# A change to a kernel

A Trainium2 kernel in raw Bass for eight cores. Each change is traced through the code before it is run; then its result is given, and at the end why.

## The inputs

The reference program's inputs, by name, type and shape, before any split over the cores:

~~~text
x: float32 [4, 128, 1024]
ctx_2048: float32 [4, 2048, 1024]
mask_BxSxS2_ff0: float32 [4, 128, 2048]
L0_xattn_Wq: float32 [1024, 1024]
L0_xattn_bq: float32 [1024]
L0_xattn_Wk: float32 [1024, 1024]
L0_xattn_bk: float32 [1024]
L0_xattn_Wv: float32 [1024, 1024]
L0_xattn_bv: float32 [1024]
L0_attn_Wq: float32 [1024, 1024]
L0_attn_Wk: float32 [1024, 1024]
L0_attn_Wv: float32 [1024, 1024]
L0_attn_Wo: float32 [1024, 1024]
L0_attn_rms_w: float32 [1024]
L0_ffn_w_gate: float32 [4096, 1024]
L0_ffn_w_up: float32 [4096, 1024]
L0_ffn_w_down: float32 [1024, 4096]
L0_ffn_ln_weight: float32 [4096]
~~~

## The kernel

This version passes the check below. Parts that the changes do not touch are left out, as marked.

~~~python
import math
from contextlib import ExitStack
import numpy as np
import concourse.bass as bass
from concourse import mybir
ALU = mybir.AluOpType
ACT = mybir.ActivationFunctionType
F32 = mybir.dt.float32
BF16 = mybir.dt.bfloat16
FP8 = mybir.dt.float8e4
I16 = mybir.dt.int16
AX = mybir.AxisListType
CORES = 8
NB = 4
P = 128
OWN = NB * P // CORES
E = 1024
EB = E // P
# ... lines 19 to 21 left out
BT = 512 // P
VT = KO // P
I = 4096
IH = I // 2
IC = IH // 512
NH = 16
HD = E // NH
# ... lines 29 to 33 left out
ULK = 3 * EB + VT
ULQ, ULV, UWO = ULK + 8, ULK + 16, ULK + 24
UNITS = ULK + 32
LOADS = [*UC[0:2], *UQ, *UC[2:4], *UK[0:4], *UC[4:8], *UK[4:8], *UC[8:12], *UV[0:4], *UC[12:], *UV[4:8], *range(ULK, UNITS)]
R, RL = 8, 4
# ... lines 39 to 48 left out
SLOT, TURN, LAST = ring_slots()
# ... lines 50 to 59 left out
ROUNDED = {"exp": 2, "keys": (4, 5, 6, 8), "merged": 12, "maximum": 15, "context": NG, "values": UP + 10,
           "decay": UP + 9, "scores": UP + 15, "norm": UP + 15, "output": DOWN,
           "hidden": DOWN + 3}
TERNARY = {"keys": (3, 4, 5, 7), "merged": 9, "maximum": 12, "context": NG, "values": UP + 8,
           "decay": UP + 8, "scores": UP + 10, "output": DOWN, "exp": 2, "hidden": DOWN + 2}
# ... lines 65 to 72 left out
def dma_order():
    before = list(zip(GATE_BEFORE + UP_BEFORE + DOWN_BEFORE, FFN_ORDER))
    order = []
    for n in range(UNITS + 1):
        order += [("f", f) for b, f in before if b == n]
        order += [("a", k) for k in LOADS[n:n + 1]]
    return order
ORDER = dma_order()
MASK_AFTER = (UC[3], UC[3], UC[7], UC[11])
def rounds_on_act(r):
# ... lines 83 to 89 stand in the diff
        def at(name, kib, shape, dt):
            return nc.alloc_sbuf_tensor_at(name, shape, dt, offset=base + int(kib * KIB))
        def f_room(f):
# ... lines 93 to 98 left out
        raw = [at(f"ffn_raw{f}", f_room(f), [P, 2048], F32) for f in range(NF)]
        w16 = [at(f"w16_{f}", f_room(f), [P, 2, 2048], I16)[:, :, 0:1024] for f in range(NF)]
        tern = [at(f"tern{f}", f_room(f - f % NG + f % NG // 4) + (2, 6, 0, 4)[f % 4], [P, 2, 1024], FP8) for f in range(DOWN)]
        tern += [at(f"tern{f}", f_room(f), [P, 2, 2048], BF16)[:, :, 0:1024] for f in range(DOWN, NF)]
        ring = [at(f"ring{s}", 128 + 4 * s, [P, 1024], F32) for s in range(R)]
        keysT = at("keysT", 188, [P, EB, 512], F32)
        x = at("x", 160, [P, E], F32)
        xT = at("xT", 164, [P, EB, P], F32)
        vnew = at("vnew", 32, [P, E], F32)
        stage = at("stage", 172, [P, E], F32)
        ktok = at("ktok", 172, [P, E], F32)
        qT = at("qT", 176, [P, EB, P], F32)
        pT = at("pT", 180, [P, BT, P], F32)
        junk = at("junk", 186, [P, 2048], FP8)
# ... lines 113 to 130 stand in the diff
        xqT = at("xqT", 184, [P, EB, OWN], BF16)
        hq16 = at("hq16", 24, [P, IH], I16)
        hqb = at("hqb", 28, [P, IH], BF16)
        hqT = at("hqT", 160, [P, IH // P, P], BF16)
        at_small = [204 * KIB]
        def small(name, shape, dt=F32):
            n = int(np.prod(shape[1:])) * (2 if dt in (BF16, I16) else 4)
            t = at(name, at_small[0] / KIB, shape, dt)
            at_small[0] += (n + 31) // 32 * 32
            return t
        ident = small("ident", [P, P])
# ... lines 142 to 155 stand in the diff
        rsum = small("rsum", [P, KB])
# ... lines 157 to 178 stand in the diff
            return ps[0:rows, b:b + 2, :].rearrange("p b c -> p (b c)")
        def sem(name):
            return es.enter_context(nc.semaphore(name))
        x_landed = sem("x_landed")
        ident_landed = sem("ident_landed")
# ... lines 184 to 186 left out
        rot_landed = sem("rot_landed")
        decay_landed = sem("decay_landed")
        wrms_landed = sem("wrms_landed")
        lnw_landed = sem("lnw_landed")
        ring_landed = [sem(f"ring_landed{s}") for s in range(R)]
        ffn_landed = [sem(f"ffn_landed{s}") for s in range(NG)]
        out_landed = sem("out_landed")
# ... lines 194 to 199 stand in the diff
        unit_used = sem("unit_used")
        tx_done = sem("tx_done")
        tq_done = sem("tq_done")
# ... lines 203 to 206 left out
        own_done = sem("own_done")
# ... lines 208 to 211 left out
        to_done = sem("to_done")
# ... lines 213 to 227 left out
        exp_done = sem("exp_done")
        alpha_done = sem("alpha_done")
        pT_ready = sem("pT_ready")
# ... lines 231 to 237 stand in the diff
        lqT_done = sem("lqT_done")
        v_act, v_dve = sem("v_act"), sem("v_dve")
        a_evac = sem("a_evac")
# ... lines 241 to 248 stand in the diff
        abs_act, abs_dve = sem("abs_act"), sem("abs_dve")
        tot_ready = sem("tot_ready")
        scales = sem("scales")
# ... lines 252 to 263 left out
        y_done = sem("y_done")
        def wait_unit(eng, k):
            eng.wait_ge(ring_landed[SLOT[k]], 16 * TURN[k])
# ... lines 267 to 272 left out
        def _(sp):
            sp.dma_start(x[:], x_in).then_inc(x_landed, 16)
            sp.dma_start(ident[:], ident_in).then_inc(ident_landed, 16)
            def source(k):
                for first, units in enumerate((UQ, UK, UV)):
                    if k in units:
                        return wx[EB * first + units.index(k)]
                return ctx[UC.index(k)] if k < ULK else wl[k - ULK]
            for kind, n in ORDER:
                if kind == "a":
                    if LAST[n] is not None:
                        sp.wait_ge(unit_used, LAST[n] + 1)
                    sp.dma_start(ring[SLOT[n]][:], source(n)).then_inc(ring_landed[SLOT[n]], 16)
                else:
                    m, u = divmod(n, NG)
                    if m == 1 and u < 2:
                        sp.wait_ge(scores_done, KB)
                    elif m == 1 and u < FIRST_UP + 1:
                        sp.wait_ge(pv_done, 1)
                    elif m == 1:
                        sp.wait_ge(ternary, u + 1)
                    elif m == 2 and u < OVER_UP:
                        sp.wait_ge(ternary, UP + FIRST_UP + u + 1)
                    elif m == 2 and u < OVER_UP + 2:
                        sp.wait_ge(unit_used, UNITS)
                    elif m == 2:
                        sp.wait_ge(gate_done, u - OVER_UP - 1)
                    sp.dma_start(raw[n][:], wf[n]).then_inc(ffn_landed[n % NG], 16)
                if (kind, n) == ("a", UQ[-1]):
                    sp.dma_start(bias[:], bqk).then_inc(bias_landed, 16)
                for b, mark in enumerate(MASK_AFTER):
                    if (kind, n) == ("a", mark):
                        if b >= 2:
                            sp.wait_ge(pt_done, b - 1)
                        sp.dma_start(sc[:, b % 2, :], mask[:, 512 * b:512 * b + 512]).then_inc(mask_landed[b % 2], 16)
                if (kind, n) == ("a", UV[-1]):
# ... lines 309 to 322 stand in the diff
            nc.gpsimd.memset(ones[:], 1.0).then_inc(consts_made, 1)
# ... lines 324 to 333 stand in the diff
                    pool.wait_ge(rstd_ready, n)
                nc.gpsimd.tensor_scalar(vpe[:], v, scale, eps, ALU.mult, ALU.add).then_inc(pchain, 1)
                pool.wait_ge(pchain, n + 2)
                nc.gpsimd.tensor_tensor(rstd[:, n:n + 1], vpe[:], mhalf[:], ALU.pow).then_inc(rstd_ready, 1)
        @block.scalar
        def _(act):
            done = {"abs": 0, "round": 0, "sums": 0}
# ... lines 341 to 345 left out
            def sum_abs(upto):
                for f in FFN_ORDER[done["abs"]:upto]:
                    if sums_on_act(f):
                        wait_ffn(act, f)
                        done["sums"] += 1
                        junk_free(abs_act, done["sums"])
                        nc.scalar.activation(junk[:], raw[f][:], ACT.Abs, accum_out=absacc[:, f:f + 1],
                                             saturate=False).then_inc(abs_act, 1)
                done["abs"] = max(done["abs"], upto)
            def round_weights(upto):
                for r in range(done["round"], upto):
# ... lines 357 to 360 left out
                    nc.scalar.activation(w16[r], raw[r][:].rearrange("p (h c) -> p h c", h=2), ACT.Copy, scale=wscale[:, m:m + 1]).then_inc(round_act, 1)
                done["round"] = max(done["round"], upto)
            def take_tokens(n):
                act.wait_ge(tx_done, 2 * n + 1)
                nc.scalar.copy(xT[:, 0:4, :].rearrange("p c t -> p (c t)"), ps[:, 4, :]).then_inc(xT_act, 1)
            def take_keys(t, b=4):
                cols = slice(t % BT * P, t % BT * P + P)
                act.wait_ge(keys_transposed, 2 * t + 1)
                if t < VT:
                    ins = nc.scalar.copy(keysT[:, 0:4, cols], ps[:, b, :].rearrange("p (c t) -> p c t", c=4))
                else:
                    for c in range(4):
                        ins = nc.scalar.activation(keysT[:, c, cols], ps[:, 4, c * P:(c + 1) * P], ACT.Identity,
                                                   bias=bias[:, EB + c:EB + c + 1])
# ... lines 375 to 378 left out
            act.wait_ge(unit_used, UQ[-1] + 1)
            nc.scalar.copy(stage[:, 0:512], ps[:, 2, :]).then_inc(q_act, 1)
# ... lines 381 to 387 left out
            for b in range(KB):
# ... lines 389 to 392 left out
                nc.scalar.activation(sc[:, b % 2, :], sc[:, b % 2, :], ACT.Exp, bias=negmax[:, b:b + 1],
                                     accum_out=rsum[:, b:b + 1]).then_inc(exp_done, 1)
                if b:
                    nc.scalar.activation(alpha[:, b:b + 1], kmax[:, b - 1:b], ACT.Exp, bias=negmax[:, b:b + 1]).then_inc(alpha_done, 1)
                if b == 1:
                    act.wait_ge(unit_used, UK[-1] + 1)
                    nc.scalar.copy(ktok[:, 0:512], ps[:, 0, :]).then_inc(k_act, 1)
# ... lines 400 to 406 left out
                        take_keys(BT * (b + 1) + j)
                        if b == MEAN_BLOCK:
                            round_weights(ROUNDED["keys"][j])
# ... lines 410 to 416 stand in the diff
            act.wait_ge(ltk_done, 1)
# ... lines 418 to 438 stand in the diff
            round_weights(ROUNDED["output"])
            sum_abs(SUMMED["output"])
            for ic in range(IC):
# ... lines 442 to 452 stand in the diff
                if ic >= 2:
                    act.wait_ge(hw_done, ic - 1)
                    act.wait_ge(hsq_done, ic - 1)
                act.wait_ge(gate_done, ic + 1)
                nc.scalar.activation(hid[:, ic % 2, :], ps[:, ic, :], ACT.Silu, scale=scg[:]).then_inc(silu_done, 1)
# ... lines 458 to 460 left out
                nc.scalar.activation(junk[:, 0:512], hid[:, ic % 2, :], ACT.Square,
                                     accum_out=hss[:, ic:ic + 1], saturate=False).then_inc(hsq_done, 1)
            round_weights(ROUNDED["hidden"])
            for m in (0, 2):
                cols = slice(512 * m, 512 * m + 512)
                act.wait_ge(hscale_done, 1)
                nc.scalar.activation(hq16[:, cols], hw[:, cols], ACT.Copy, scale=hsc[:]).then_inc(hq16_act, 1)
            act.wait_ge(thq_done, 1)
            nc.scalar.copy(hqT[:, 0:8, :].rearrange("p c t -> p (c t)"), ps[:, 3, :].bitcast(BF16)).then_inc(hqT_act, 1)
# ... lines 470 to 472 left out
        def _(dve):
            count = [0]
            done = {"abs": 0, "round": 0}
            def link(ins):
                count[0] += 1
                ins.then_inc(chain, 1)
                dve.wait_ge(chain, count[0])
            def sum_abs(upto):
                for f in FFN_ORDER[done["abs"]:upto]:
                    if not sums_on_act(f):
                        wait_ffn(dve, f)
                        nc.vector.tensor_reduce(absacc[:, f:f + 1], raw[f][:], AX.X, ALU.add,
                                                apply_absolute_value=True).then_inc(abs_dve, 1)
                done["abs"] = max(done["abs"], upto)
            def mean_sum(m):
# ... lines 488 to 491 left out
                nc.vector.tensor_reduce(tot[:, m:m + 1], absacc[:, NG * m:NG * m + NG], AX.X, ALU.add).then_inc(tot_ready, 1)
            def mean_take(m):
                dve.wait_ge(mean_done, m + 1)
                link(nc.vector.tensor_scalar(wmean[:, m:m + 1], ps[:, MEAN_BANK[m], 0:1], 1.0 / (I * E), 1e-5,
                                             ALU.mult, ALU.max))
# ... lines 497 to 503 left out
            def make_ternary(upto):
                for r in range(done["round"], upto):
                    m, n = divmod(r, NG)
                    scale = wscale[:, m:m + 1]
# ... lines 508 to 518 left out
            def layer_stats(src):
                for h in range(2):
                    ins = nc.vector.bn_stats(stats[:, h, :], src[:, 512 * h:512 * h + 512])
                link(ins)
                nc.vector.bn_aggr(mv[:], stats[:].rearrange("p h s -> p (h s)")).then_inc(var_ready, 1)
# ... lines 524 to 526 left out
            def take_tokens(n):
                dve.wait_ge(tx_done, 2 * n + 2)
                nc.vector.tensor_copy(xT[:, 4:8, :].rearrange("p c t -> p (c t)"), ps[:, 5, :]).then_inc(xT_dve, 1)
            dve.wait_ge(x_landed, 16)
            layer_stats(x)
            dve.wait_ge(ident_landed, 16)
            nc.vector.tensor_copy(identb[:], ident[:]).then_inc(consts_made, 1)
            normalise(stage[:], x[:], 0).then_inc(normed, 1)
            take_tokens(0)
            def take_keys(t, b=4):
                cols = slice(t % BT * P, t % BT * P + P)
# ... lines 538 to 547 left out
            dve.wait_ge(unit_used, UQ[-1] + 1)
            nc.vector.tensor_copy(stage[:, 512:E], ps[:, 3, :]).then_inc(q_dve, 1)
# ... lines 550 to 556 left out
            for b in range(KB):
# ... lines 558 to 564 left out
                link(nc.vector.tensor_reduce(kmax[:, b:b + 1], block_sc, AX.X, ALU.max))
                if b:
                    link(nc.vector.tensor_tensor(kmax[:, b:b + 1], kmax[:, b:b + 1], kmax[:, b - 1:b], ALU.max))
                nc.vector.tensor_scalar(negmax[:, b:b + 1], kmax[:, b:b + 1], -1.0, None, ALU.mult).then_inc(max_done, 1)
                if b == 1:
                    dve.wait_ge(unit_used, UK[-1] + 1)
                    nc.vector.tensor_copy(ktok[:, 512:E], ps[:, 1, :]).then_inc(k_dve, 1)
# ... lines 572 to 574 left out
                if b == KB - 1:
                    make_ternary(TERNARY["maximum"])
                    dve.wait_ge(bv_landed, 16)
                    dve.wait_ge(unit_used, UV[-1] + 1)
                    for h in range(2):
                        half = slice(512 * h, 512 * h + 512)
                        nc.vector.tensor_tensor(vnew[:, half], ps[:, h, :], vnew[:, half], ALU.add).then_inc(vnew_done, 1)
                dve.wait_ge(pt_done, b + 1)
                nc.vector.tensor_copy(pT[:].rearrange("p c t -> p (c t)"), ps[:, 7, :]).then_inc(pT_ready, 1)
                if b < KB - 1:
# ... lines 585 to 588 left out
                    dve.wait_ge(unit_used, UC[BT * b + BT - 1] + 1)
                    if b:
                        dve.wait_ge(alpha_done, b)
                        dve.wait_ge(merged, b)
                        nc.vector.scalar_tensor_tensor(octx[:], octx[:], alpha[:, b:b + 1], pair(2), ALU.mult, ALU.add).then_inc(merged, 1)
                    else:
                        nc.vector.tensor_copy(octx[:], pair(2)).then_inc(merged, 1)
# ... lines 596 to 599 left out
            for b in range(1, KB):
                before = rsum[:, 0:1] if b == 1 else den[:, b - 1:b]
                link(nc.vector.scalar_tensor_tensor(den[:, b:b + 1], before, alpha[:, b:b + 1], rsum[:, b:b + 1], ALU.mult, ALU.add))
            link(nc.vector.reciprocal(rinv[:, 0:1], den[:, KB - 1:KB]))
            link(nc.vector.tensor_tensor(rinv[:, 1:2], rinv[:, 0:1], alpha[:, KB - 1:KB], ALU.mult))
            dve.wait_ge(merged, KB - 1)
            link(nc.vector.scalar_tensor_tensor(x[:], octx[:], rinv[:, 1:2], x[:], ALU.mult, ALU.add))
            make_ternary(TERNARY["context"])
            dve.wait_ge(pv_done, 1)
            for h in range(2):
                cols = slice(512 * h, 512 * h + 512)
                nc.vector.scalar_tensor_tensor(x[:, cols], ps[:, 2 + h, :], rinv[:, 0:1], x[:, cols],
                                               ALU.mult, ALU.add).then_inc(x_added, 1)
            dve.wait_ge(x_added, 2)
# ... lines 614 to 643 stand in the diff
            dve.wait_ge(unit_used, UWO)
            nc.vector.tensor_copy(vtok[:, 512:E], ps[:, 1, :]).then_inc(v_dve, 1)
            make_ternary(TERNARY["decay"])
            dve.wait_ge(decay_landed, 16)
            for par in range(2):
                dve.wait_ge(a_done, par + 1)
# ... lines 650 to 679 stand in the diff
            dve.wait_ge(lnb_done, IC)
            sum_abs(SUMMED["products"])
            def hidden(ic):
                cols = slice(512 * ic, 512 * ic + 512)
                dve.wait_ge(up_done, ic + 1)
                dve.wait_ge(silu_done, ic + 1)
                nc.vector.scalar_tensor_tensor(hid[:, ic % 2, :], ps[:, 4 + ic, :], scu[:], hid[:, ic % 2, :],
                                               ALU.mult, ALU.mult).then_inc(hid_done, 1)
# ... lines 688 to 690 left out
                nc.vector.tensor_tensor(hw[:, cols], hid[:, ic % 2, :], lnb[:, cols], ALU.mult).then_inc(hw_done, 1)
                dve.wait_ge(hw_done, ic + 1)
                return nc.vector.tensor_reduce(hmax[:, ic:ic + 1], hw[:, cols], AX.X, ALU.max, apply_absolute_value=True)
# ... lines 694 to 698 left out
            link(ins)
            nc.vector.tensor_reduce(hst[:, 1:2], hmax[:], AX.X, ALU.max)
            dve.wait_ge(hsq_done, IC)
            nc.vector.tensor_reduce(hst[:, 0:1], hss[:], AX.X, ALU.add).then_inc(hst_ready, 1)
            dve.wait_ge(swap_done, 1)
            dve.wait_ge(hst_ready, 1)
            nc.vector.tensor_tensor(hsum[:], hst[:, 0:1], ps[:, 1, 0:1], ALU.add).then_inc(var_ready, 1)
            link(nc.vector.tensor_tensor(amax[:, 1:2], hst[:, 1:2], ps[:, 1, 1:2], ALU.max))
            round_ahead(ROUNDED_ON_DVE[2][0])
            dve.wait_ge(rstd_ready, 5)
            link(nc.vector.tensor_scalar(amax[:, 1:2], amax[:, 1:2], rstd[:, 4:5], 1e-5, ALU.mult, ALU.max))
            link(nc.vector.reciprocal(s127[:, 1:2], amax[:, 1:2]))
            nc.vector.scalar_tensor_tensor(hsc[:], s127[:, 1:2], 127.0, rstd[:, 4:5], ALU.mult, ALU.mult).then_inc(hscale_done, 1)
            dve.wait_ge(hscale_done, 1)
            for m in (1, 3):
                cols = slice(512 * m, 512 * m + 512)
                nc.vector.tensor_scalar(hq16[:, cols], hw[:, cols], hsc[:], 127.0, ALU.mult, ALU.min).then_inc(hq16_dve, 1)
            for m in range(4):
                cols = slice(512 * m, 512 * m + 512)
# ... lines 718 to 721 left out
                nc.vector.tensor_scalar(hqb[:, cols], hq16[:, cols], -128.0, 127.0, ALU.max, ALU.min).then_inc(hq_done, 1)
            make_ternary(TERNARY["hidden"])
            dve.wait_ge(thq_done, 2)
# ... lines 725 to 733 stand in the diff
                pe.wait_ge(normed, n + 1)
                for c in range(EB):
                    ins = nc.tensor.transpose(ps[:, 4 + c // 4, (c % 4) * P:(c % 4 + 1) * P],
                                              stage[:, c * P:(c + 1) * P], ident[:])
# ... lines 738 to 741 left out
            def project(units, b, chunks, lhs):
                for c in chunks:
                    wait_unit(pe, units[c])
                    for h in range(2):
# ... lines 746 to 751 stand in the diff
                    if c % 4 == 3:
                        ins.then_inc(done, 1)
            def transpose_keys(t, b=4):
# ... lines 755 to 762 left out
                transpose_features(ring[SLOT[UC[t]]] if t < VT else ktok, b, keys_transposed)
            def scores(b):
                pe.wait_ge(keysT_act, BT * (b + 1))
                pe.wait_ge(keysT_dve, BT * (b + 1))
                for c in range(EB):
                    ins = nc.tensor.matmul(ps[:, 6, :], qT[:, c, :], keysT[:, c, :], start=(c == 0), stop=(c == EB - 1))
                ins.then_inc(scores_done, 1)
            def block_values(b):
                pe.wait_ge(exp_done, b + 1)
                for c in range(BT):
                    ins = nc.tensor.transpose(ps[:, 7, c * P:(c + 1) * P], sc[:, b % 2, c * P:(c + 1) * P], ident[:])
                ins.then_inc(pt_done, 1)
                for c in range(BT):
# ... lines 776 to 784 left out
                    values = ring[SLOT[UC[t]]] if t < VT else vnew
# ... lines 786 to 788 left out
                    if t < VT:
                        ins.then_inc(unit_used, 1)
# ... lines 791 to 795 left out
            pe.wait_ge(ident_landed, 16)
# ... lines 797 to 799 left out
            project(UQ, 2, range(EB), xT)
# ... lines 801 to 809 left out
            for b, (units, chunks) in enumerate(((UK, range(0, 4)), (UK, range(4, 8)), (UV, range(0, 4)), (UV, range(4, 8)))):
# ... lines 811 to 813 left out
                if units is UV and chunks[0] == 0:
                    pe.wait_ge(k_act, 1)
                    pe.wait_ge(k_dve, 1)
                project(units, 0, chunks, xT)
                if b == MEAN_BLOCK:
                    pe.wait_ge(scales, 1)
# ... lines 820 to 841 stand in the diff
            pe.wait_ge(lqT_done, 1)
            pe.wait_ge(scales, 2)
            for par in range(2):
                rows = slice(HD * par, HD * par + HD)
                for hp in range(NH // 2):
                    ins = nc.tensor.matmul(ps[:, (5, 2)[par], hp * OWN:(hp + 1) * OWN], lkT[rows, hp, :], lqT[rows, hp, :],
                                           start=True, stop=True)
                ins.then_inc(a_done, 1)
# ... lines 850 to 880 stand in the diff
                for c in range(EB):
                    f = first + 4 * ic + c // 2
                    pe.wait_ge(ternary, f + 1)
                    for t in range(2):
                        ins = nc.tensor.matmul(ps[OWN * t:OWN * t + OWN, b + ic, :], xqT[:, c, :],
                                               tern[f][:, c % 2, 512 * t:512 * t + 512], start=(c == 0), stop=(c == EB - 1))
                ins.then_inc(done, 1)
            pe.wait_ge(lnb_done, IC)
            for ic in range(IC):
# ... lines 890 to 896 stand in the diff
                pe.wait_ge(hq_done, 2 * m + 2)
                for c in range(8):
                    j = 8 * m + c
                    ins = nc.tensor.transpose(ps[:, 3 + m, :].bitcast(BF16)[:, c * P:(c + 1) * P], hqb[:, j * P:(j + 1) * P], identb[:])
# ... lines 901 to 903 left out
            for ib in range(I // P):
# ... lines 905 to 907 left out
                for h in range(2):
                    ins = nc.tensor.matmul(ps[OWN * h:OWN * h + OWN, 2, :], hqT[:, j, OWN * t:OWN * t + OWN], tern[f][:, ib % 2, 512 * h:512 * h + 512],
                                           start=(ib == 0), stop=(ib == I // P - 1))
            ins.then_inc(down_done, 1)
def _constants(half):
    own = np.arange(OWN * half, OWN * half + OWN)
    order = np.concatenate([own, np.arange(OWN * (1 - half), OWN * (1 - half) + OWN)])
    freq = (1.0 / 1024.0) ** np.linspace(0.0, 1.0, HD // 4, dtype=np.float32)
    freq = np.concatenate([freq.astype(np.float32), np.zeros(HD // 4, np.float32)])
    theta = order.astype(np.float32)[:, None] * freq[None, :]
# ... lines 918 to 923 stand in the diff
    diff = own[None, :] - order[:, None]
# ... lines 925 to 931 stand in the diff
        for ic in range(IC):
            rows[t, ic, ic, t] = 1.0
    return rows.reshape(2 * IC, IC * P)
def kernel(**inputs):
    import concourse.bacc as _bacc
    from concourse.bass_utils import run_bass_kernel_spmd as _run
    a = {k: np.asarray(v) for k, v in inputs.items()}
    ctx = a["ctx_2048"]
    def rows(w_io):
        return w_io.reshape(EB, P, E)
    def hidden_units(w):
        return w.reshape(2, IC, 512, EB // 2, 2, P).transpose(1, 3, 5, 4, 0, 2).reshape(NG, P, 2048)
    down = a["L0_ffn_w_down"].T.reshape(NG, 2, P, E).transpose(0, 2, 1, 3).reshape(NG, P, 2048)
    shared = {
        "wx": np.concatenate([rows(a[f"L0_xattn_W{n}"].T) for n in "qkv"]),
        "bqk": np.concatenate([a[f"L0_xattn_b{n}"].reshape(EB, P) for n in "qk"]).T,
        "bv": a["L0_xattn_bv"],
        "wl": np.concatenate([rows(a[f"L0_attn_W{n}"]) for n in "kqvo"]),
        "wf": np.concatenate([hidden_units(a["L0_ffn_w_gate"]), hidden_units(a["L0_ffn_w_up"]), down]),
        "lnw_in": np.stack([a["L0_ffn_ln_weight"].reshape(2 * IC, 512), _spread()], axis=1),
        "rmsw": a["L0_attn_rms_w"].reshape(EB, P).T,
        "ident_in": np.eye(P, dtype=np.float32),
# ... lines 954 to 973 stand in the diff
        maps.append({k: one[k] if k in one else shared[k] for k in names})
    nc = _bacc.Bacc("TRN2", target_bir_lowering=False, num_devices=CORES)
    args = [nc.dram_tensor(k, maps[0][k].shape, F32, kind="ExternalInput").ap() for k in names]
    out = nc.dram_tensor("out", (OWN, E), F32, kind="ExternalOutput").ap()
    build(nc, *args, out)
    r = _run(nc, maps, core_ids=list(range(CORES)))
    return np.stack([np.concatenate([r.results[2 * b]["out"], r.results[2 * b + 1]["out"]]) for b in range(NB)])
~~~

## The check

Each version is built for the chip and then run in the instruction-level simulator with its race detector on. The run must end, and the outputs must be finite and agree with the reference within bounds. A version can fail by a data race, a semaphore race, a deadlock, NaN or inf, wrong values, a read of memory that it has not written, or a refusal by the build. The simulator fills memory that was never written with NaN and refuses most reads of bytes that still belong to an earlier tile. The race detector takes semaphore waits and drains, with what follows from them, as order. Queue order serves between TensorE's matmuls and transposes, except in the row-tile case below; on another engine it does not order a compute instruction's write after an earlier compute instruction's read, whatever the distance. It also counts as data races, when nothing orders them, two engines on one PSUM bank and 32-partition quadrant, reads included; two matmuls from different row tiles of one tiling mode into one bank and quadrant; and two Pool instructions in which different Q7 cores both read or both write the same 16 partitions, the cores being counted from each operand's start partition. A wait on an engine's compute instruction covers its earlier compute instructions. Most reads of SBUF or PSUM bytes last written under another tensor's name are refused, padding included.

## Change 1, to the kernel above

~~~diff
--- before.py
+++ after.py
@@ -83,7 +83,7 @@
     return r % NG not in ROUNDED_ON_DVE[r // NG]
 def sums_on_act(f):
     return f % NG not in SUMMED_ON_DVE[f // NG]
-def build(nc, x_in, mask, ctx, wx, bqk, bv, wl, wf, lnw_in, rmsw, rot_cos, rot_sin, decay, ident_in, swap_in, out):
+def build(nc, x_in, mask, ctx, wx, bqk, bv, wl, wf, lnw_in, rmsw, rot_in, decay, ident_in, swap_in, out):
     es = ExitStack()
     with es:
         base = (nc.sbuf_base + 31) // 32 * 32
@@ -113,18 +113,18 @@
         octx = at("octx", 168, [P, E], F32)
         sc = at("sc", 182, [P, 2, 512], F32)
         rot1 = at("rot1", 180, [P, E], F32)
-        otok = at("otok", 164, [P, E], F32)
+        otok = at("otok", 164, [P, E // 2], F32)
         asb = at("asb", 160, [P, 2, 512], F32)
-        xd = at("xd", 168, [P, E], F32)
+        xd = at("xd", 168, [P, E // 2], F32)
         rot2 = at("rot2", 172, [P, E], F32)
-        oT = at("oT", 172, [P, EB, P], F32)
+        oT = at("oT", 172, [P, EB, OWN], F32)
         lkT = at("lkT", 176, [P, EB, P], F32)
         vtok = at("vtok", 180, [P, E], F32)
         lqT = at("lqT", 184, [P, EB, OWN], F32)
-        xn3 = at("xn3", 160, [P, E], F32)
+        xn3 = at("xn3", 160, [P, E // 2], F32)
         hw = at("hw", 160, [P, IH], F32)
-        xq16 = at("xq16", 172, [P, E], I16)
-        xqb = at("xqb", 174, [P, E], BF16)
+        xq16 = at("xq16", 172, [P, E // 2], I16)
+        xqb = at("xqb", 174, [P, E // 2], BF16)
         hid = at("hid", 172, [P, 2, 512], F32)
         lnw = at("lnw", 164, [2 * IC, 2, 512], F32)
         lnb = at("lnb", 176, [P, IH], F32)
@@ -142,14 +142,11 @@
         swap = small("swap", [P, P])
         identb = small("identb", [P, P], BF16)
         ones = small("ones", [P, P])
-        cosT = small("cosT", [P, HD])
-        sinT = small("sinT", [P, HD])
+        rot = small("rot", [P, 4, HD])
         bias = small("bias", [P, 2 * EB])
         wrms = small("wrms", [P, EB])
-        mhalf = small("mhalf", [P, 1])
         stats = small("stats", [P, 2, 6])
         mv = small("mv", [P, 2])
-        vpe = small("vpe", [P, 1])
         rstd = small("rstd", [P, 5])
         kmax = small("kmax", [P, KB])
         negmax = small("negmax", [P, KB])
@@ -157,22 +154,17 @@
         alpha = small("alpha", [P, KB])
         den = small("den", [P, KB])
         rinv = small("rinv", [P, 2])
-        ssq = small("ssq", [P, 1])
         absacc = small("absacc", [P, NF])
         tot = small("tot", [P, 3])
         wmean = small("wmean", [P, 3])
         wscale = small("wscale", [P, 3])
         amax = small("amax", [P, 2])
         s127 = small("s127", [P, 2])
-        isx = small("isx", [P, 1])
-        scg = small("scg", [P, 1])
-        scu = small("scu", [P, 1])
         hss = small("hss", [P, IC])
         hmax = small("hmax", [P, IC])
         hst = small("hst", [P, 2])
-        hsum = small("hsum", [P, 1])
-        hsc = small("hsc", [P, 1])
-        yscale = small("yscale", [P, 1])
+        scalars = small("scalars", [P, 10])
+        mhalf, vpe, ssq, ssum, isx, scg, scu, hsum, hsc, yscale = (scalars[:, n:n + 1] for n in range(10))
         assert base + at_small[0] <= nc.sbuf_usable_end, (base + at_small[0], nc.sbuf_usable_end)
         ps = es.enter_context(nc.psum_tensor("ps", [P, 8, 512], F32))
         def pair(b, rows=P):
@@ -194,6 +186,10 @@
         consts_made = sem("consts_made")
         var_ready = sem("var_ready")
         ssq_ready = sem("ssq_ready")
+        ssum_ready = sem("ssum_ready")
+        xstats_ready = sem("xstats_ready")
+        xmax_ready = sem("xmax_ready")
+        xswap_done = sem("xswap_done")
         rstd_ready = sem("rstd_ready")
         chain = sem("chain")
         pchain = sem("pchain")
@@ -231,7 +227,7 @@
         merged = sem("merged")
         vnew_done = sem("vnew_done")
         x_added = sem("x_added")
-        xd_act, xd_dve = sem("xd_act"), sem("xd_dve")
+        xd_act = sem("xd_act")
         krot_done = sem("krot_done")
         qrot_done = sem("qrot_done")
         lkT_act, lkT_dve = sem("lkT_act"), sem("lkT_dve")
@@ -241,8 +237,6 @@
         o_act, o_dve = sem("o_act"), sem("o_dve")
         oT_act, oT_dve = sem("oT_act"), sem("oT_dve")
         xscale_done = sem("xscale_done")
-        xd_kept = sem("xd_kept")
-        xq16_done = sem("xq16_done")
         xq_done = sem("xq_done")
         xqT_done = sem("xqT_done")
         lnb_done = sem("lnb_done")
@@ -309,14 +303,13 @@
                     sp.wait_ge(ternary, FIRST_UP + 1)
                     sp.dma_start(vnew[:], bv.partition_broadcast(P)).then_inc(bv_landed, 16)
                 if (kind, n) == ("a", UC[8]):
-                    sp.dma_start(cosT[:], rot_cos).then_inc(rot_landed, 16)
-                    sp.dma_start(sinT[:], rot_sin).then_inc(rot_landed, 16)
+                    sp.dma_start(rot[:].rearrange("p k d -> p (k d)"), rot_in).then_inc(rot_landed, 16)
                     sp.dma_start(swap[:], swap_in).then_inc(ident_landed, 16)
                     sp.dma_start(wrms[:], rmsw).then_inc(wrms_landed, 16)
             sp.wait_ge(y_done, 1)
             for h in range(2):
                 sp.dma_start(out[:, 512 * h:512 * h + 512],
-                             xd[OWN * h:OWN * h + OWN, 0:512]).then_inc(out_landed, 16)
+                             xd[OWN * h:OWN * h + OWN, :]).then_inc(out_landed, 16)
             sp.wait_ge(out_landed, 32)
         @block.gpsimd
         def _(pool):
@@ -324,10 +317,10 @@
             nc.gpsimd.memset(mhalf[:], -0.5).then_inc(pchain, 1)
             pool.wait_ge(pchain, 1)
             for n, (v, scale, eps) in enumerate([(mv[:, 1:2], 1.0, 1e-5), (mv[:, 1:2], 1.0, 1e-5),
-                                                 (ssq[:], 1.0 / E, 1e-5), (mv[:, 1:2], 1.0, 1e-5),
+                                                 (ssum[:], 1.0 / E, 1e-5), (mv[:, 1:2], 1.0, 1e-5),
                                                  (hsum[:], 1.0 / I, 1e-6)]):
                 if n == 2:
-                    pool.wait_ge(ssq_ready, 1)
+                    pool.wait_ge(ssum_ready, 1)
                 else:
                     pool.wait_ge(var_ready, n + 1 if n < 2 else n)
                 if n:
@@ -410,7 +403,7 @@
             round_weights(ROUNDED["context"])
             take_tokens(1)
             act.wait_ge(own_done, 1)
-            nc.scalar.copy(xd[:, 0:512], ps[:, 6, :]).then_inc(xd_act, 1)
+            nc.scalar.copy(xd[:], ps[:, 6, :]).then_inc(xd_act, 1)
             round_weights(NG)
             act.dma_start(asb[:], decay).then_inc(decay_landed, 16)
             sum_abs(DOWN)
@@ -418,21 +411,24 @@
             nc.scalar.copy(lkT[:, 0:4, :].rearrange("p c t -> p (c t)"), ps[:, 6, :]).then_inc(lkT_act, 1)
             round_weights(ROUNDED["values"])
             act.wait_ge(ltq_done, 1)
-            nc.scalar.copy(lqT[:].rearrange("p c t -> p (c t)"), ps[:, 4, :]).then_inc(lqT_done, 1)
+            nc.scalar.copy(lqT[:].rearrange("p (h j) t -> p j h t", h=2), ps[:, 4, :].rearrange("p (j h t) -> p j h t", j=4, h=2)).then_inc(lqT_done, 1)
             act.wait_ge(unit_used, UWO)
             nc.scalar.copy(vtok[:, 0:512], ps[:, 0, :]).then_inc(v_act, 1)
             round_weights(ROUNDED["scores"])
             act.wait_ge(o_done, 1)
-            nc.scalar.copy(otok[:, 0:512], ps[:, 6, :]).then_inc(o_act, 1)
+            nc.scalar.copy(otok[:, 0:256], ps[:, 6, 0:256]).then_inc(o_act, 1)
             junk_free(ssq_ready, 1)
+            act.wait_ge(o_act, 1)
             act.wait_ge(o_dve, 1)
-            nc.scalar.activation(junk[:, 0:E], pair(6), ACT.Square, accum_out=ssq[:],
+            nc.scalar.activation(junk[:, 0:512], otok[:], ACT.Square, accum_out=ssq[:],
                                  saturate=False).then_inc(ssq_ready, 1)
             round_weights(ROUNDED["norm"])
             act.wait_ge(to_done, 1)
             act.wait_ge(wrms_landed, 16)
-            for c in range(4):
-                ins = nc.scalar.activation(oT[:, c, :], ps[:, 4, c * P:(c + 1) * P], ACT.Copy, scale=wrms[:, c:c + 1])
+            for j in range(2):
+                for h in range(2):
+                    c = 4 * h + j
+                    ins = nc.scalar.activation(oT[:, c, :], ps[:, 4, j * P + h * OWN:j * P + h * OWN + OWN], ACT.Copy, scale=wrms[:, c:c + 1])
             ins.then_inc(oT_act, 1)
             act.wait_ge(to_done, 2)
             act.dma_start(lnw[:], lnw_in).then_inc(lnw_landed, 16)
@@ -442,11 +438,9 @@
                 act.wait_ge(spread_done, ic + 1)
                 nc.scalar.copy(lnb[:, 512 * ic:512 * ic + 512], ps[:, 4 + ic, :]).then_inc(lnb_done, 1)
             sum_abs(SUMMED["residual"])
-            act.wait_ge(xscale_done, 1)
-            nc.scalar.activation(xq16[:, 0:512], xn3[:, 0:512], ACT.Copy, scale=s127[:, 0:1]).then_inc(xq16_done, 1)
             act.wait_ge(txq_done, 1)
-            nc.scalar.copy(xqT[:].rearrange("p c t -> p (c t)"), ps[:, 2, 0:256].bitcast(BF16)).then_inc(xqT_done, 1)
-            nc.scalar.copy(xd[OWN:P, 0:512], xd[OWN:P, 512:E]).then_inc(xd_kept, 1)
+            nc.scalar.copy(xqT[:].rearrange("p (h j) t -> p j h t", h=2),
+                           ps[:, 2, 0:256].bitcast(BF16).rearrange("p (j h t) -> p j h t", j=4, h=2)).then_inc(xqT_done, 1)
             sum_abs(SUMMED["tokens"])
             act.wait_ge(scg_ready, 1)
             for ic in range(IC):
@@ -614,30 +608,27 @@
             layer_stats(x)
             normalise(stage[:], x[:], 1).then_inc(normed, 1)
             take_tokens(1)
-            dve.wait_ge(own_done, 1)
-            nc.vector.tensor_copy(xd[:, 512:E], ps[:, 7, :]).then_inc(xd_dve, 1)
-            def rotate(dst, b, rows):
-                heads = "p (h d) -> p h d"
+            def rotate(dst, src, k, heads):
+                cols = slice(0, heads * HD)
+                whole = "p (h d) -> p h d"
                 halves = "p (h s d) -> p h s d"
-                table = [rows, NH, HD]
-                src = pair(b, rows)
-                nc.vector.tensor_tensor(rot1[0:rows].rearrange(heads, h=NH), src.rearrange(heads, h=NH),
-                                        cosT[0:rows].unsqueeze(1).broadcast_to(table), ALU.mult)
+                nc.vector.tensor_tensor(rot1[:, cols].rearrange(whole, h=heads), src.rearrange(whole, h=heads),
+                                        rot[:, k, :].unsqueeze(1).broadcast_to([P, heads, HD]), ALU.mult)
                 for s in range(2):
                     d = slice(32 * s, 32 * s + 32)
-                    ins = nc.vector.tensor_tensor(dst[0:rows].rearrange(halves, h=NH, s=2)[:, :, s, :],
-                                                  src.rearrange(halves, h=NH, s=2)[:, :, 1 - s, :],
-                                                  sinT[0:rows, d].unsqueeze(1).broadcast_to([rows, NH, 32]), ALU.mult)
+                    ins = nc.vector.tensor_tensor(dst[:, cols].rearrange(halves, h=heads, s=2)[:, :, s, :],
+                                                  src.rearrange(halves, h=heads, s=2)[:, :, 1 - s, :],
+                                                  rot[:, k + 1, d].unsqueeze(1).broadcast_to([P, heads, 32]), ALU.mult)
                 link(ins)
-                return nc.vector.tensor_tensor(dst[0:rows], dst[0:rows], rot1[0:rows], ALU.add)
+                return nc.vector.tensor_tensor(dst[:, cols], dst[:, cols], rot1[:, cols], ALU.add)
             make_ternary(NG)
-            dve.wait_ge(rot_landed, 32)
+            dve.wait_ge(rot_landed, 16)
             dve.wait_ge(unit_used, ULQ)
-            rotate(rot2, 0, P).then_inc(krot_done, 1)
+            rotate(rot2, pair(0), 0, NH).then_inc(krot_done, 1)
             dve.wait_ge(ltk_done, 2)
             nc.vector.tensor_copy(lkT[:, 4:8, :].rearrange("p c t -> p (c t)"), ps[:, 7, :]).then_inc(lkT_dve, 1)
             dve.wait_ge(unit_used, ULV)
-            rotate(rot2, 2, OWN).then_inc(qrot_done, 1)
+            rotate(rot2, ps[:, 2, :], 2, NH // 2).then_inc(qrot_done, 1)
             mean_sum(1)
             mean_take(1)
             make_ternary(TERNARY["values"])
@@ -650,30 +641,41 @@
                 nc.vector.tensor_tensor(asb[:, par, :], ps[:, (5, 2)[par], :], asb[:, par, :], ALU.mult).then_inc(a_evac, 1)
             make_ternary(TERNARY["scores"])
             dve.wait_ge(o_done, 1)
-            nc.vector.tensor_copy(otok[:, 512:E], ps[:, 7, :]).then_inc(o_dve, 1)
+            nc.vector.tensor_copy(otok[:, 256:512], ps[:, 7, 0:256]).then_inc(o_dve, 1)
             dve.wait_ge(to_done, 2)
             dve.wait_ge(wrms_landed, 16)
-            for c in range(4, EB):
-                ins = nc.vector.tensor_scalar(oT[:, c, :], ps[:, 3, (c - 4) * P:(c - 3) * P], wrms[:, c:c + 1], None, ALU.mult)
+            for j in range(2, 4):
+                for h in range(2):
+                    c = 4 * h + j
+                    ins = nc.vector.tensor_scalar(oT[:, c, :], ps[:, 3, (j - 2) * P + h * OWN:(j - 2) * P + h * OWN + OWN],
+                                                  wrms[:, c:c + 1], None, ALU.mult)
             ins.then_inc(oT_dve, 1)
+            dve.wait_ge(ssq_ready, 1)
+            dve.wait_ge(xswap_done, 1)
+            nc.vector.tensor_tensor(ssum[:], ssq[:], ps[:, 7, 0:1], ALU.add).then_inc(ssum_ready, 1)
             make_ternary(TERNARY["output"])
             sum_abs(SUMMED["output"])
             dve.wait_ge(unit_used, UNITS)
             dve.wait_ge(rstd_ready, 3)
-            link(nc.vector.scalar_tensor_tensor(xd[:], pair(0), rstd[:, 2:3], xd[:], ALU.mult, ALU.add))
-            layer_stats(xd)
+            dve.wait_ge(xd_act, 1)
+            link(nc.vector.scalar_tensor_tensor(xd[:], ps[:, 0, :], rstd[:, 2:3], xd[:], ALU.mult, ALU.add))
+            nc.vector.bn_stats(stats[:, 0, :], xd[:]).then_inc(xstats_ready, 1)
+            dve.wait_ge(xswap_done, 2)
+            link(nc.vector.tensor_copy(stats[:, 1, :], ps[:, 7, 0:6]))
+            nc.vector.bn_aggr(mv[:], stats[:].rearrange("p h s -> p (h s)")).then_inc(var_ready, 1)
             dve.wait_ge(var_ready, 3)
             link(nc.vector.tensor_scalar(xn3[:], xd[:], mv[:, 0:1], None, ALU.subtract))
-            link(nc.vector.tensor_reduce(amax[:, 0:1], xn3[:], AX.X, ALU.max, apply_absolute_value=True))
+            nc.vector.tensor_reduce(amax[:, 0:1], xn3[:], AX.X, ALU.max, apply_absolute_value=True).then_inc(xmax_ready, 1)
+            dve.wait_ge(xmax_ready, 1)
+            dve.wait_ge(xswap_done, 3)
+            link(nc.vector.tensor_tensor(amax[:, 0:1], amax[:, 0:1], ps[:, 7, 0:1], ALU.max))
             dve.wait_ge(rstd_ready, 4)
             link(nc.vector.tensor_scalar(amax[:, 0:1], amax[:, 0:1], rstd[:, 3:4], 1e-5, ALU.mult, ALU.max))
             link(nc.vector.reciprocal(s127[:, 0:1], amax[:, 0:1]))
             nc.vector.scalar_tensor_tensor(s127[:, 0:1], s127[:, 0:1], 127.0, rstd[:, 3:4], ALU.mult, ALU.mult).then_inc(xscale_done, 1)
             dve.wait_ge(xscale_done, 1)
-            link(nc.vector.tensor_scalar(xq16[:, 512:E], xn3[:, 512:E], s127[:, 0:1], 127.0, ALU.mult, ALU.min))
-            nc.vector.tensor_scalar(xqb[:, 512:E], xq16[:, 512:E], -128.0, 127.0, ALU.max, ALU.min).then_inc(xq_done, 1)
-            dve.wait_ge(xq16_done, 1)
-            nc.vector.tensor_scalar(xqb[:, 0:512], xq16[:, 0:512], -128.0, 127.0, ALU.max, ALU.min).then_inc(xq_done, 1)
+            link(nc.vector.tensor_scalar(xq16[:], xn3[:], s127[:, 0:1], 127.0, ALU.mult, ALU.min))
+            nc.vector.tensor_scalar(xqb[:], xq16[:], -128.0, 127.0, ALU.max, ALU.min).then_inc(xq_done, 1)
             link(nc.vector.tensor_scalar(isx[:], amax[:, 0:1], 1.0 / 127.0, None, ALU.mult))
             nc.vector.tensor_scalar(scg[:], isx[:], wmean[:, 0:1], None, ALU.mult).then_inc(scg_ready, 1)
             link(nc.vector.tensor_scalar(scu[:], isx[:], wmean[:, 1:2], None, ALU.mult))
@@ -725,9 +727,8 @@
             nc.vector.tensor_copy(hqT[:, 8:16, :].rearrange("p c t -> p (c t)"), ps[:, 4, :].bitcast(BF16)).then_inc(hqT_dve, 1)
             link(nc.vector.tensor_scalar(yscale[:], amax[:, 1:2], 1.0 / 127.0, wmean[:, 2:3], ALU.mult, ALU.mult))
             make_ternary(NF)
-            dve.wait_ge(xd_kept, 1)
             dve.wait_ge(down_done, 1)
-            nc.vector.scalar_tensor_tensor(xd[:, 0:512], ps[:, 2, :], yscale[:], xd[:, 0:512], ALU.mult, ALU.add).then_inc(y_done, 1)
+            nc.vector.scalar_tensor_tensor(xd[:], ps[:, 2, :], yscale[:], xd[:], ALU.mult, ALU.add).then_inc(y_done, 1)
         @block.tensor
         def _(pe):
             def transpose_tokens(n):
@@ -746,6 +747,16 @@
                         ins = nc.tensor.matmul(ps[:, b + h, :], lhs[:, c, :], ring[SLOT[units[c]]][:, 512 * h:512 * h + 512],
                                                start=(c == 0), stop=(c == EB - 1))
                     ins.then_inc(unit_used, 1)
+            def project_halves(units, b, chunks, lhs):
+                for c in chunks:
+                    wait_unit(pe, units[c])
+                    for h in range(2):
+                        ins = nc.tensor.matmul(ps[OWN * h:OWN * h + OWN, b, :], lhs[:, c, 0:OWN],
+                                               ring[SLOT[units[c]]][:, 512 * h:512 * h + 512],
+                                               start=(c == 0), stop=(c == EB - 1))
+                    ins.then_inc(unit_used, 1)
+            def across(src, n, done):
+                nc.tensor.matmul(ps[:, 7, 0:n], swap[:], src, start=True, stop=True).then_inc(done, 1)
             def transpose_features(src, b, done):
                 for c in range(EB):
                     ins = nc.tensor.transpose(ps[:, b + c // 4, (c % 4) * P:(c % 4 + 1) * P], src[:, c * P:(c + 1) * P], ident[:])
@@ -820,22 +831,20 @@
                 block_values(b)
             transpose_tokens(1)
             for h in range(2):
-                for t in range(2):
-                    ins = nc.tensor.matmul(ps[OWN * t:OWN * t + OWN, 6 + h, :], ident[:, 0:OWN], x[:, 512 * h:512 * h + 512],
-                                           start=True, stop=True)
+                ins = nc.tensor.matmul(ps[OWN * h:OWN * h + OWN, 6, :], ident[:, 0:OWN], x[:, 512 * h:512 * h + 512],
+                                       start=True, stop=True)
             ins.then_inc(own_done, 1)
             project(range(ULK, ULK + EB), 0, range(EB), xT)
-            project(range(ULQ, ULQ + EB), 2, range(EB), xT)
+            project_halves(range(ULQ, ULQ + EB), 2, range(EB), xT)
             pe.wait_ge(krot_done, 1)
             pe.wait_ge(xd_act, 1)
-            pe.wait_ge(xd_dve, 1)
             transpose_features(rot2, 6, ltk_done)
             project(range(ULV, ULV + EB), 0, range(MEAN_CHUNK), xT)
             mean_weight(1)
             project(range(ULV, ULV + EB), 0, range(MEAN_CHUNK, EB), xT)
             pe.wait_ge(qrot_done, 1)
-            for c in range(EB):
-                ins = nc.tensor.transpose(ps[:, 4, c * OWN:(c + 1) * OWN], rot2[0:OWN, c * P:(c + 1) * P], ident[0:OWN, 0:OWN])
+            for j in range(4):
+                ins = nc.tensor.transpose(ps[:, 4, j * P:(j + 1) * P], rot2[:, j * P:(j + 1) * P], ident[:])
             ins.then_inc(ltq_done, 1)
             pe.wait_ge(lkT_act, 1)
             pe.wait_ge(lkT_dve, 1)
@@ -850,31 +859,37 @@
             pe.wait_ge(a_evac, 2)
             pe.wait_ge(v_act, 1)
             pe.wait_ge(v_dve, 1)
-            for h in range(NH):
+            for g in range(NH // 2):
                 for t in range(2):
-                    ins = nc.tensor.matmul(ps[OWN * t:OWN * t + OWN, 6 + h // 8, (h % 8) * HD:(h % 8 + 1) * HD],
+                    h = g + t * (NH // 2)
+                    ins = nc.tensor.matmul(ps[OWN * t:OWN * t + OWN, 6 + g // 4, (g % 4) * HD:(g % 4 + 1) * HD],
                                            asb[:, h % 2, (h // 2) * OWN:(h // 2 + 1) * OWN], vtok[:, h * HD:(h + 1) * HD],
                                            start=True, stop=True)
             ins.then_inc(o_done, 1)
             pe.wait_ge(o_act, 1)
             pe.wait_ge(o_dve, 1)
-            for c in range(EB):
-                o = (c % 4) * P
-                ins = nc.tensor.transpose(ps[:, 4 - c // 4, o:o + P], otok[:, c * P:(c + 1) * P], ident[:])
-                if c % 4 == 3:
+            for j in range(4):
+                ins = nc.tensor.transpose(ps[:, 4 - j // 2, (j % 2) * P:(j % 2 + 1) * P], otok[:, j * P:(j + 1) * P], ident[:])
+                if j % 2 == 1:
                     ins.then_inc(to_done, 1)
+            pe.wait_ge(ident_landed, 32)
+            pe.wait_ge(ssq_ready, 1)
+            across(ssq[:], 1, xswap_done)
             pe.wait_ge(oT_act, 1)
             pe.wait_ge(oT_dve, 1)
-            project(range(UWO, UWO + EB), 0, range(EB), oT)
+            project_halves(range(UWO, UWO + EB), 0, range(EB), oT)
+            pe.wait_ge(xstats_ready, 1)
+            across(stats[:, 0, :], 6, xswap_done)
             pe.wait_ge(lnw_landed, 16)
             for ic in range(IC):
                 nc.tensor.matmul(ps[:, 4 + ic, :], lnw[:, 1, ic * P:(ic + 1) * P], lnw[:, 0, :],
                                  start=True, stop=True).then_inc(spread_done, 1)
+            pe.wait_ge(xmax_ready, 1)
+            across(amax[:, 0:1], 1, xswap_done)
             pe.wait_ge(consts_made, 2)
-            pe.wait_ge(xq_done, 2)
-            for c in range(EB):
-                ins = nc.tensor.transpose(ps[:, 2, :].bitcast(BF16)[:, c * OWN:(c + 1) * OWN], xqb[0:OWN, c * P:(c + 1) * P],
-                                          identb[0:OWN, 0:OWN])
+            pe.wait_ge(xq_done, 1)
+            for j in range(4):
+                ins = nc.tensor.transpose(ps[:, 2, :].bitcast(BF16)[:, j * P:(j + 1) * P], xqb[:, j * P:(j + 1) * P], identb[:])
             ins.then_inc(txq_done, 1)
             pe.wait_ge(xqT_done, 1)
             def hidden_products(first, b, ic, done):
@@ -890,7 +905,6 @@
                 hidden_products(GATE, 0, ic, gate_done)
                 hidden_products(UP, 4, ic, up_done)
             mean_weight(2)
-            pe.wait_ge(ident_landed, 32)
             pe.wait_ge(hst_ready, 1)
             nc.tensor.matmul(ps[:, 1, 0:2], swap[:], hst[:], start=True, stop=True).then_inc(swap_done, 1)
             for m in range(2):
@@ -918,6 +932,8 @@
     cos, sin = np.cos(theta), np.sin(theta)
     rot_cos = np.concatenate([cos, cos], axis=1).astype(np.float32)
     rot_sin = np.concatenate([sin, -sin], axis=1).astype(np.float32)
+    twice = np.concatenate([np.arange(OWN), np.arange(OWN)])
+    rot = np.concatenate([rot_cos, rot_sin, rot_cos[twice], rot_sin[twice]], axis=1)
     start = 2.0 ** (-2.0 ** (-(math.log2(NH) - 3)))
     slopes = np.array([start * start ** i for i in range(NH)], np.float32)
     r = np.exp(-slopes)
@@ -925,7 +941,7 @@
     decay = np.zeros((P, 2, NH // 2, OWN), np.float32)
     for h in range(NH):
         decay[:, h % 2, h // 2, :] = np.where(diff >= 0, r[h] ** np.maximum(diff, 0).astype(np.float32), 0.0)
-    return order, rot_cos, rot_sin, decay.reshape(P, 2, 512)
+    return order, rot, decay.reshape(P, 2, 512)
 def _spread():
     rows = np.zeros((2, IC, IC, 2, OWN), np.float32)
     for t in range(2):
@@ -954,20 +970,19 @@
         "swap_in": np.roll(np.eye(P, dtype=np.float32), P // 2, axis=1),
     }
     shared = {k: np.ascontiguousarray(v, dtype=np.float32) for k, v in shared.items()}
-    names = ["x_in", "mask", "ctx", "wx", "bqk", "bv", "wl", "wf", "lnw_in", "rmsw", "rot_cos", "rot_sin", "decay",
+    names = ["x_in", "mask", "ctx", "wx", "bqk", "bv", "wl", "wf", "lnw_in", "rmsw", "rot_in", "decay",
              "ident_in", "swap_in"]
     maps = []
     for core in range(CORES):
         b, half = divmod(core, 2)
-        order, rot_cos, rot_sin, decay = _constants(half)
+        order, rot, decay = _constants(half)
         old = ctx[b, :KO, :]
         mask = a["mask_BxSxS2_ff0"][b][order]
         one = {
             "x_in": a["x"][b][order],
             "mask": np.concatenate([mask[:, :KO], mask[:, KO:][:, order]], axis=1),
             "ctx": old.reshape(VT, P, E),
-            "rot_cos": rot_cos,
-            "rot_sin": rot_sin,
+            "rot_in": rot,
             "decay": decay,
         }
         one = {k: np.ascontiguousarray(v, dtype=np.float32) for k, v in one.items()}
~~~

### Trace

1. The diff, hunk by hunk.
- `build`, `rot`, `_constants`, `names`: two rotary tables become one `[P, 4, HD]` table, rows 2 and 3 repeating the own tokens.
- `otok`, `xd`, `xn3`, `xq16`, `xqb`: half width. `oT` becomes `[P, EB, OWN]`.
- Nine small tensors become columns of `scalars`, with `ssum` added.
- New semaphores: `ssum_ready`, `xstats_ready`, `xmax_ready`, `xswap_done`. Dropped: `xd_dve`, `xd_kept`, `xq16_done`.
- SP: one rotary DMA; the output comes from `xd`.
- Pool: case 2 reads `ssum`.
- ACT: `lqT`, `otok`, `oT` and `xqT` rearranged; Square reads `otok`; `xq16` and `xd_kept` work removed.
- DVE: `rotate` generalised; half-width `otok`, `oT` and `xd`; three exchanges read from bank 7.
- PE: `project_halves`, `across` (bank 7), and 4 transposes instead of 8 in three places.

2. Space. `rot` adds 512 bytes over the two tables. The nine removed scalars free 288 and `scalars` costs 64, so net growth is 288.
- In bytes: ident 512, swap 512, identb 256, ones 512, rot 1024, bias 64, stats 64 and scalars 64 give 3008.
- `absacc` with NF = 48 takes 192, giving 3200. The 17 remaining pieces at 32 bytes (wrms, mv, rstd, kmax, negmax, rsum, alpha, den, rinv, tot, wmean, wscale, amax, s127, hss, hmax, hst) add 544, giving 3744.
- 204 KiB + 3744 = 212640 against about 212,800 usable. The base offset is not printed, but about 200 bytes remain.

3. Rotary table. `rot_in` is [128, 256], which matches `rot[:].rearrange("p k d -> p (k d)")`. One DMA gives 16, and `dve.wait_ge(rot_landed, 16)` matches. For q, partition p holds token p % 64, and `rot_cos[twice]` gives that row.

4. Own rows. With M = 64, h = 0 writes partitions 0-63 of bank 6 and h = 1 writes 64-127. Both use all 128 rows, so they share a row tile, and their quadrants are disjoint. ACT copies bank 6 after `own_done`, and PE waits `xd_act` before rewriting it. Nothing reads bank 7 here now, so dropping `xd_dve` leaves no reader unguarded: `krot_done` covers DVE's earlier bank 7 read. The removed DVE wait on `own_done` is covered by `unit_used` ULQ.

5. `project_halves` for q: bank 2, halves in separate quadrants. `start=(c == 0)` clears only the quadrants written, so the second half's clear leaves the first alone. `unit_used` rises on h = 1, and PE matmuls complete in order.

6. `lqT`. Chunk j places partition h*64+t at column j*128+h*64+t, for feature h*512+j*128+f, which is chunk c = 4h+j. The ACT rearrangement `"p (h j) t -> p j h t"` agrees at j = 0, h = 0 (c = 0), j = 2, h = 1 (c = 6) and j = 3, h = 1 (c = 7).

7. Attention output. With g = 0, t = 1, head 8 goes to partitions 64-127 of bank 6, columns 0-63. With g = 7, t = 1, head 15 goes to bank 7, columns 192-255. Copies of columns 0:256 from each bank fill `otok`. The `otok` transposes put j = 0, 1 in bank 4 and j = 2, 3 in bank 3, and both `oT` loops read them with c = 4h+j.

8. Who reads `otok`, and who overwrites it? `otok` occupies 164-166 KiB. Square now reads it on ACT, after `o_act` and `o_dve`. `lnw = at("lnw", 164, [2 * IC, 2, 512], F32)` covers 164-168 KiB on 8 partitions, and ACT issues that DMA after `act.wait_ge(to_done, 2)`.
- Does `to_done` 2 imply that Square finished? PE's transposes wait only on `o_act` 1 and `o_dve` 1, so no. Previously Square read PSUM.
- The printed waits between Square and the DMA are `to_done` 1, `wrms_landed` and `to_done` 2, none of which counts Square. The DMA is issued by the sequencer, which by the Trainium skill's PSUM page waits for dispatch, not completion, of earlier engine instructions.
- The insides of `round_weights` are partly left out. On the printed lines this is an unordered write after a read.

9. First exchange. PE waits `ssq_ready` 1 and writes bank 7, column 0. The bank's previous reader, the DVE `otok` copy, is covered by `o_dve`. DVE waits `ssq_ready` and `xswap_done` 1; one input is in PSUM and one in SBUF, which is legal. Pool takes `ssum` on `ssum_ready`. There is no cycle: Square precedes ACT's part of `oT`, and the exchange precedes PE's wait on `oT`.

10. Second exchange. DVE raises `xstats_ready`; PE writes `ps[:, 7, 0:6]` and raises `xswap_done` to 2; DVE copies those six columns. PE's write follows DVE's `ssum` read because `xstats_ready` is a later DVE increment.
- What does PE do next? It waits `lnw_landed` 16 and runs the spread loop into `ps[:, 4 + ic, :]`. IC = IH // 512 = 2048 // 512 = 4, so the targets are banks 4, 5, 6 and, at ic = 3, bank 7, all 512 columns and all partitions.
- Is the DVE copy done by then? `lnw_landed` comes from a DMA ACT issued after `to_done` 2, which has no link to that copy. No PE wait lies between `across(stats...)` and ic = 3 that DVE raises after the copy. The spread write and DVE's read of bank 7 are therefore unordered, on the same bytes.

11. Third exchange. PE waits `xmax_ready` 1, a DVE increment, and writes `ps[:, 7, 0:1]`. ACT still has to read bank 7 for `lnb`: `nc.scalar.copy(lnb[...], ps[:, 4 + ic, :])` at ic = 3, after `spread_done` 4. Does DVE or PE wait on `lnb_done` before this write? PE's `pe.wait_ge(lnb_done, IC)` stands after the hidden products begin to be set up, behind `xqT_done`; DVE's `dve.wait_ge(lnb_done, IC)` also comes after the quantisation. The write and ACT's read are unordered. If the write lands first, column 0 of that `lnb` block is replaced by a maximum.

12. Remaining places. `bn_aggr` rewrites `mv` after `rstd_ready` 3, past Pool's earlier reads, and `var_ready` still reaches 3 there. `xq_done` 1 matches the single increment. The 4 bf16 transposes fill 512 slots of bank 2, and `xqT` uses the same c = 4h+j. `yscale` and `xd` have all 128 partitions written.

13. Weighing. The layout and counts hold. Bank 7 serves both as exchange bank and as the fourth spread bank, with unordered pairs PE against DVE and PE against ACT; the `lnw` DMA over `otok` adds another. Wrong values could follow from the overwritten column, but the detector flags the unordered accesses first. The forecast is a data race, a PSUM bank conflict among them.

Verdict before the run: it fails with a data race (chance of passing: 4 in 100).

### Result

The version failed with a data race.

~~~text
RaceCondition: Single-core race (core 0)
WRITE(lnw_226) without proper synchronization with prior op READ(otok_213) which is Activation instruction #91, but this WRITE is only synchronized with Activation instructions through #90. The current op is SDMA packets on HWDGE queue of Activation (qActDynamicHW) engines 0,1,2,3,4,5,6,7 (#1 on engine 0).
Prior Instruction I-725 : ACT Activation wait:S[o_dve]>=1 out=[dt.float8e4@junk_209_set:[[2048, 128], [1, 512]], dt.float32@scalars_257_set+2:[[10, 128], [1, 1]]] in=[dt.float32@otok_213_set:[[512, 128], [1, 512]], 0, 1, 0] func=ActivationFunctionType.Square  update:S[ssq_ready]++1
Current Instruction I-733 : ACT DMACopy wait:S[to_done]>=2 out=[dt.float32@lnw_226_set:[[1024, 8], [1, 1024]]] in=[dt.float32@lnw_in_set:[[1024, 8], [1, 1024]]] queue=qActDynamicHW mode=Copy oob_is_err=True cce_op=AluOpType.bypass single_packet=False ant_dge_precooked=True  update:S[lnw_landed]+=16
~~~

## Trying a fix

Step 8 found this fault: instruction #91, I-725, is its Square reading `otok_213`, and I-733 is its `lnw_226` DMA, ordered only through #90. The DMA needs `ssq_ready` 1. Steps 10 and 11 name the bank 7 pairs; bank 1, free after `v_dve`, cures both.

~~~diff
--- before.py
+++ after.py
@@ -432,4 +432,5 @@
             ins.then_inc(oT_act, 1)
             act.wait_ge(to_done, 2)
+            act.wait_ge(ssq_ready, 1)
             act.dma_start(lnw[:], lnw_in).then_inc(lnw_landed, 16)
             round_weights(ROUNDED["output"])
@@ -653,5 +654,5 @@
             dve.wait_ge(ssq_ready, 1)
             dve.wait_ge(xswap_done, 1)
-            nc.vector.tensor_tensor(ssum[:], ssq[:], ps[:, 7, 0:1], ALU.add).then_inc(ssum_ready, 1)
+            nc.vector.tensor_tensor(ssum[:], ssq[:], ps[:, 1, 0:1], ALU.add).then_inc(ssum_ready, 1)
             make_ternary(TERNARY["output"])
             sum_abs(SUMMED["output"])
@@ -662,5 +663,5 @@
             nc.vector.bn_stats(stats[:, 0, :], xd[:]).then_inc(xstats_ready, 1)
             dve.wait_ge(xswap_done, 2)
-            link(nc.vector.tensor_copy(stats[:, 1, :], ps[:, 7, 0:6]))
+            link(nc.vector.tensor_copy(stats[:, 1, :], ps[:, 1, 0:6]))
             nc.vector.bn_aggr(mv[:], stats[:].rearrange("p h s -> p (h s)")).then_inc(var_ready, 1)
             dve.wait_ge(var_ready, 3)
@@ -669,5 +670,5 @@
             dve.wait_ge(xmax_ready, 1)
             dve.wait_ge(xswap_done, 3)
-            link(nc.vector.tensor_tensor(amax[:, 0:1], amax[:, 0:1], ps[:, 7, 0:1], ALU.max))
+            link(nc.vector.tensor_tensor(amax[:, 0:1], amax[:, 0:1], ps[:, 1, 0:1], ALU.max))
             dve.wait_ge(rstd_ready, 4)
             link(nc.vector.tensor_scalar(amax[:, 0:1], amax[:, 0:1], rstd[:, 3:4], 1e-5, ALU.mult, ALU.max))
@@ -757,5 +758,5 @@
                     ins.then_inc(unit_used, 1)
             def across(src, n, done):
-                nc.tensor.matmul(ps[:, 7, 0:n], swap[:], src, start=True, stop=True).then_inc(done, 1)
+                nc.tensor.matmul(ps[:, 1, 0:n], swap[:], src, start=True, stop=True).then_inc(done, 1)
             def transpose_features(src, b, done):
                 for c in range(EB):
~~~

Square needs only the two `otok` copies, so the new wait closes no cycle. Bank 1 was last read under `v_dve`, which PE has awaited; `xstats_ready`, `xmax_ready` and `xq_done` order each exchange read before PE's next write there, gate products included. Bank 7 keeps only the spread. The space total is unchanged. Left-out lines using bank 1, or a fault the first one hid, remain the risk; a pass is likely. Chance of passing: 87 in 100.

The patched version passed the check.

The run confirms that the patched version passes; it was not run on a chip. The patch cures the reported fault and gives up only the overlap of the `lnw` DMA with Square. The bank 1 hunks were not tested alone. A PE wait on `ssq_ready` before the `otok` transposes would also serve. "Bank 7 keeps only the spread" is false: `ps[:, 6 + g // 4, ...]` and the up products at `4 + ic` use it too. "Square needs only the two `otok` copies" is too strong: it also stands behind `junk_free(ssq_ready, 1)`, whose body is left out. That the new wait closes no cycle rests on the run.

## Why change 1 failed

The deciding rule is the check's: waits and drains give order, and a wait on one reader's completion covers another reader only if that other one is ordered before it, as an earlier compute instruction is before a compute instruction of the same engine. Here `to_done` is raised by PE, and nothing orders Square before it. In the passing kernel Square read `pair(6)` in PSUM, and the other readers of `otok`, the transposes, were covered by `to_done`.

The Trainium skill's PSUM page adds that a sequencer waits only for earlier instructions to be dispatched, so a chip could also overwrite `otok` on partitions 0 to 7 under Square and spoil their sums; not run.

The trace in hindsight. The forecast was right, and step 8 decided it: it asked whether `to_done` 2 implies that Square finished. Steps 2, 7 and 10 hold on a recount: 3008 + 192 + 544 = 3744 bytes, about 200 spare; heads 8 and 15 land in bank 6 columns 0-63 and bank 7 columns 192-255; IC = 4, so the spread loop ends in bank 7.

Step 13 expected a data race, a bank conflict among its causes; the run reported the `lnw` pair. The printed lines support both bank 7 races of steps 10 and 11, but no run tested them: the first stopped at `lnw`, and the patched version has the exchanges in bank 1. Step 8 left the unprinted part of `round_weights` open; the message settles that nothing there ordered Square.

To carry over. When a change moves an operand from PSUM to an SBUF tensor whose bytes a later DMA reuses, check that the DMA waits on that new reader's completion or on something ordered after it. A semaphore raised by a reader on another engine does not cover it unless that reader itself is ordered after the new one, and issuing the DMA from the new reader's own engine does not replace the wait.
